# A change to a kernel

A Trainium2 kernel in Tile for eight cores. Each change is traced through the code before it is run; then its result is given, and at the end why.

## The inputs

From the reference program:

~~~python
kernel_name = 'mk_sandwich_d1_jaxref_r4_f4a655'
~~~

The reference program's inputs, by name, type and shape, before any split over the cores:

~~~text
L0_attn_x: bfloat16 [4, 1024, 256]
L0_attn_norm_w: bfloat16 [256]
L0_attn_in_proj_w: bfloat16 [256, 1024]
L0_attn_conv_w: bfloat16 [512, 1, 4]
L0_attn_dt_w: bfloat16 [512, 512]
L0_attn_dt_b: bfloat16 [512]
L0_attn_A_log: bfloat16 [512, 16]
L0_attn_B_w: bfloat16 [512, 16]
L0_attn_C_w: bfloat16 [512, 16]
L0_attn_D_skip: bfloat16 [512]
L0_attn_out_proj_w: bfloat16 [512, 256]
L0_ffn_gate_w: bfloat16 [256, 8]
L0_ffn_Wg: bfloat16 [8, 256, 704]
L0_ffn_Wu: bfloat16 [8, 256, 704]
L0_ffn_Wd: bfloat16 [8, 704, 256]
L0_ffn_Sg: bfloat16 [256, 352]
L0_ffn_Su: bfloat16 [256, 352]
L0_ffn_Sd: bfloat16 [352, 256]
~~~

## The kernel

This version passes the check below. Parts that the changes do not touch are left out, as marked.

~~~python
import contextlib
import concourse.bass as bass
import concourse.tile as tile
from concourse import mybir
from concourse.libnrt import (
    PhysicalAddress,
    TRN2_NUM_CORES_PER_NODE,
    get_dma_mask_from_physical,
    logical_to_physical_core_id,
)
from concourse.kernels.custom_comms.operand import DstId, remote_transfer
from concourse.masks import make_identity, make_upper_triangular
F32, F16, BF = mybir.dt.float32, mybir.dt.float16, mybir.dt.bfloat16
ACT = mybir.ActivationFunctionType
OP = mybir.AluOpType
# ... lines 16 to 27 stand in the diff
    return {
        "L0_attn_x": (("core_a", "core_b"), None, None),
        "L0_attn_dt_w": (None, "hbm"),
        "L0_attn_dt_b": ("hbm",),
        "L0_attn_A_log": ("hbm", None),
        "L0_attn_D_skip": ("hbm",),
    }
def core_at(arm, rank):
    base = arm.logical - arm.logical % 8
    return logical_to_physical_core_id((base + rank) % TRN2_NUM_CORES_PER_NODE, arm.node_id_4, trn_type="TRN2")
def kernel(tc, ins, outs):
    nc = tc.nc
    V, S, G, P, Y = nc.vector, nc.scalar, nc.gpsimd, nc.tensor, nc.sync
    I = {k.replace("L0_attn_", "").replace("L0_ffn_", ""): v for k, v in ins.items()}
    out = outs[0]
    pid = Y.partition_id()
    hh = Y.snap(pid % 2)
    own = Y.snap(hh * 256)
    oth = Y.snap(256 - hh * 256)
    es = contextlib.ExitStack()
    with es:
        es.enter_context(tc.manual_schedule(engines={ET.Activation, ET.DVE, ET.PE, ET.Pool, ET.SP}))
        cst = es.enter_context(tc.sbuf_pool(name="cst", bufs=1))
        big = es.enter_context(tc.sbuf_pool(name="big", bufs=1))
        st = es.enter_context(tc.sbuf_pool(name="st", bufs=4))
        dr = es.enter_context(tc.tile_pool(name="dr", bufs=1, space=bass.MemoryType.DRAM))
        pre_stack = contextlib.ExitStack()
        pre = pre_stack.enter_context(tc.sbuf_pool(name="pre", bufs=1))
        xin = pre.tile([128, 8, D], BF, name="xin")
# ... lines 57 to 59 left out
        cw = pre.tile([128, 4, 4], BF, name="cw")
        csrc = I["conv_w"][:, 0, :]
        wdt = pre.tile([128, 4, 256], BF, name="wdt")
        wbc = pre.tile([128, 4, 32], BF, name="wbc")
        wo = cst.tile([128, 4, 256], BF, name="wo")
        alog = pre.tile([128, 2, 16], BF, name="alog")
        S.dma_start(out=xin[:, 0:4, :], in_=xsrc[:, 0:4, :])
        S.dma_start(out=alog[:], in_=I["A_log"][:, :].rearrange("(k p) s -> p k s", p=128))
        HALF = ((0, own), (1, oth))
        for j, o in HALF:
            Y.dma_start(out=win[:, :, 512 + j * 256:512 + (j + 1) * 256], in_=wsrc[:, :, bass.ds(o + 512, 256)])
            Y.dma_start(out=win[:, :, j * 256:(j + 1) * 256], in_=wsrc[:, :, bass.ds(o, 256)])
            Y.dma_start(out=cw[:, 2 * j:2 * j + 2, :], in_=csrc[bass.ds(o, 256), :].rearrange("(k p) c -> p k c", p=128))
        nw = pre.tile([128, 2], BF, name="nw")
        S.dma_start(out=nw[:], in_=I["norm_w"][:].rearrange("(k p) -> p k", p=128))
        S.dma_start(out=xin[:, 4:8, :], in_=xsrc[:, 4:8, :])
        for j, o in HALF:
            sl = slice(2 * j, 2 * j + 2)
# ... lines 78 to 85 stand in the diff
        make_identity(nc, ident[:])
        nhalf = cst.tile([128, 8], F32, name="nhalf")
        G.memset(nhalf[:], -0.5)
        cwf = pre.tile([128, 4, 4], F32, name="cwf")
        cdg = pre.tile([128, 4, 4, 128], F16, name="cdg")
# ... lines 91 to 97 stand in the diff
        wu = big.tile([128, NE, 2, IM], BF, name="wu")
        sg = big.tile([128, 2, ISH], BF, name="sg")
        su = big.tile([128, 2, ISH], BF, name="su")
        sd = big.tile([128, 3, 256], BF, name="sd")
        gw = cst.tile([128, 2, 8], BF, name="gw")
        xo = cst.tile([128, NCH, D], BF, name="xo")
        def load_weights(part):
            if part == 0:
                for j, o in HALF:
                    Y.dma_start(out=wo[:, 2 * j:2 * j + 2, :], in_=I["out_proj_w"][bass.ds(o, 256), :].rearrange("(k p) c -> p k c", p=128))
                Y.dma_start(out=gw[:], in_=I["gate_w"][:, :].rearrange("(k p) e -> p k e", p=128))
                Y.dma_start(out=xo[:], in_=I["x"][0, :, :].rearrange("(c hf p) d -> hf p c d", hf=2, p=128)[bass.ds(hh, 1), :, :, :].rearrange("o p c d -> (o p) c d"))
                Y.dma_start(out=sg[:, :, 0:ISH], in_=I["Sg"][:, :].rearrange("(k p) i -> p k i", p=128))
                Y.dma_start(out=su[:, :, 0:ISH], in_=I["Su"][:, :].rearrange("(k p) i -> p k i", p=128))
                Y.dma_start(out=sd[:, 0:2, :], in_=I["Sd"][0:256, :].rearrange("(k p) d -> p k d", p=128))
                Y.dma_start(out=sd[0:96, 2, :], in_=I["Sd"][256:352, :])
            for e in range(2 * part, 2 * part + 2):
                Y.dma_start(out=wg[:, e, :, 0:IM], in_=I["Wg"][e].rearrange("(k p) i -> p k i", p=128))
                Y.dma_start(out=wu[:, e, :, 0:IM], in_=I["Wu"][e].rearrange("(k p) i -> p k i", p=128))
        ybuf = big.tile([128, 2, NCH, 2, HC], F16, name="ybuf")
        yrecv = big.tile([128, NCH, 2, HC], F16, name="yrecv")
        yown = big.tile([128, NCH, 2, HC], F16, name="yown")
        zT = big.tile([128, 2, 512], F16, name="zT")
        x1 = big.tile([128, NCH, D], F32, name="x1")
        zt = big.tile([128, NCH, D], F16, name="zt")
        mask = big.tile([128, NCH, 8], F16, name="mask")
        comb = big.tile([128, NCH, 8], F16, name="comb")
        posm = big.tile([128, NCH, 8], F16, name="posm")
        flag = big.tile([128, 1], mybir.dt.int32, name="flag")
        iota = cst.tile([128, CAP], F16, name="iota")
        G.iota(iota[:], pattern=[[1, CAP]], base=0, channel_multiplier=0, allow_small_or_imprecise_dtypes=True)
        upper = cst.tile([128, 128], F16, name="upper")
        make_upper_triangular(nc, upper[:], diag=False)
        ones = cst.tile([128, 128], F16, name="ones")
        G.memset(ones[:], 1.0)
        fin = big.tile([128, NCH, D], BF, name="fin")
        hv = V.snap(V.partition_id() % 2)
        def rstd_of(var_ap, eps, n, tag, mul=1.0):
            r = st.tile([128, n], F32, name=tag + str(n))
            V.tensor_scalar(out=r[:], in0=var_ap, scalar1=mul, scalar2=eps, op0=OP.mult, op1=OP.add)
            G.tensor_tensor(out=r[:], in0=r[:], in1=nhalf[:, 0:n], op=OP.pow)
            return r
        def stats(srcs, tag):
            n = len(srcs)
            mv = st.tile([128, n, 2], F32, name=f"mv{tag}{n}")
            s6 = st.tile([128, n, 6], F32, name=f"s6{tag}{n}")
            for i, s in enumerate(srcs):
                V.bn_stats(out=s6[:, i, :], in_=s)
            for i in range(n):
                V.bn_aggr(out=mv[:, i, :], in_=s6[:, i, :])
            return mv
# ... lines 149 to 152 left out
        def pair_exchange(c0, c1, name):
            dst = yrecv[:, c0:c1].rearrange("p c j t -> p (c j t)")
            with tc.collective(replica_groups=GROUPS, shared_outs=[dst], sems=1, stream=name) as tcc:
                for arm in tc.SwitchCoreId([ET.Pool], n=4 * TRN2_NUM_CORES_PER_NODE):
                    rank = arm.logical % 8
                    ph = core_at(arm, rank ^ 1)
# ... lines 159 to 167 left out
        pm = es.enter_context(tc.psum_pool(name="pm", bufs=2))
        pt = es.enter_context(tc.psum_pool(name="pt", bufs=2))
        py = es.enter_context(tc.psum_pool(name="py", bufs=1))
        def gate1(cs):
            ps = []
            for i, c in enumerate(cs):
                ptile = pm.tile([128, D], F32, name="px" if i % 2 else "pg")
                for k in range(4):
                    src = yown if k < 2 else yrecv
                    P.matmul(ptile[:], lhsT=src[:, c, k % 2, :], rhs=wo[:, k, :], start=(k == 0), stop=(k == 3))
                ps.append(ptile)
            n = len(cs)
            mv = stats([p[:] for p in ps], "o")
            r = rstd_of(mv[:, :, 1], 1e-5, n, "ro")
            if n > 1:
                nm = neg_mean_r(mv, r, n, "o")
            for i, c in enumerate(cs):
                if n > 1:
                    S.activation(out=x1[:, c, :], in_=ps[i][:], func=ACT.Identity, scale=r[:, i:i + 1], bias=nm[:, i:i + 1])
                else:
                    V.tensor_scalar(out=x1[:, c, :], in0=ps[i][:], scalar1=mv[:, i, 0:1], scalar2=r[:, i:i + 1], op0=OP.subtract, op1=OP.mult)
        def gate1b(cs):
            n = len(cs)
            V.tensor_tensor(out=x1[:, cs[0]:cs[0] + n, :], in0=x1[:, cs[0]:cs[0] + n, :], in1=xo[:, cs[0]:cs[0] + n, :], op=OP.add)
            mv = stats([x1[:, c, :] for c in cs], "z")
            r = rstd_of(mv[:, :, 1], 1e-5, n, "rz")
            return mv, r
        def gate2a(cs, mv, r):
            n = len(cs)
            pl = pm.tile([128, n, 8], F32, name="px")
            if n > 1:
                nm = neg_mean_r(mv, r, n, "z")
            for i, c in enumerate(cs):
                if n > 1:
                    S.activation(out=zt[:, c, :], in_=x1[:, c, :], func=ACT.Identity, scale=r[:, i:i + 1], bias=nm[:, i:i + 1])
                else:
                    V.tensor_scalar(out=zt[:, c, :], in0=x1[:, c, :], scalar1=mv[:, i, 0:1], scalar2=r[:, i:i + 1], op0=OP.subtract, op1=OP.mult)
                pz = pt.tile([128, 2, 128], F16, name="ptr")
                for k in range(2):
                    P.transpose(pz[:, k, :], zt[:, c, k * 128:(k + 1) * 128], ident[:])
                if n > 1:
                    S.activation(out=zT[:, :, c * 128:(c + 1) * 128], in_=pz[:], func=ACT.Copy)
                else:
                    V.tensor_copy(out=zT[:, :, c * 128:(c + 1) * 128], in_=pz[:])
                for k in range(2):
                    P.matmul(pl[:, i, :], lhsT=zT[:, k, c * 128:(c + 1) * 128], rhs=gw[:, k, :], start=(k == 0), stop=(k == 1))
            return pl
        def gate2b(cs, pl):
            n = len(cs)
            c0 = cs[0]
            sl = slice(c0, c0 + n)
# ... lines 219 to 224 left out
            pp = pm.tile([128, n, 8], F32, name="pg")
            for i, c in enumerate(cs):
                P.matmul(pp[:, i, :], lhsT=upper[:], rhs=mask[:, c, :], start=True, stop=(c == 0))
                for q in range(c):
                    P.matmul(pp[:, i, :], lhsT=ones[:], rhs=mask[:, q, :], start=False, stop=(q == c - 1))
            S.activation(out=lg[:], in_=lg[:], func=ACT.Exp)
            m2 = st.tile([128, n, 8], F32, name=f"m2{n}")
            V.tensor_scalar(out=m2[:], in0=mask[:, sl, :], scalar1=-NOSLOT, scalar2=NOSLOT, op0=OP.mult, op1=OP.add)
            V.tensor_tensor(out=posm[:, sl, :], in0=pp[:], in1=m2[:], op=OP.add)
            V.tensor_tensor(out=lg[:], in0=lg[:], in1=mask[:, sl, :], op=OP.mult)
            den = st.tile([128, n, 1], F32, name=f"den{n}")
            V.tensor_reduce(out=den[:], in_=lg[:], axis=mybir.AxisListType.X, op=OP.add)
            V.reciprocal(out=den[:], in_=den[:])
            V.tensor_tensor(out=comb[:, sl, :], in0=lg[:], in1=den[:].broadcast_to([128, n, 8]), op=OP.mult)
        def overflow_flag():
            pn = pm.tile([128, 8], F32, name="pg")
            for q in range(NCH):
                P.matmul(pn[:], lhsT=ones[:], rhs=mask[:, q, :], start=(q == 0), stop=(q == NCH - 1))
            mx = st.tile([128, 1], F32, name="mx")
            V.tensor_reduce(out=mx[:], in_=pn[:], axis=mybir.AxisListType.X, op=OP.max)
            V.tensor_scalar(out=flag[:], in0=mx[:], scalar1=CAP + 0.5, scalar2=None, op0=OP.is_gt)
        with tc.sbuf_pool(name="ph", bufs=1) as ph, tc.sbuf_pool(name="wk1", bufs=2) as wk, tc.sbuf_pool(name="w3", bufs=3) as w3, tc.sbuf_pool(name="wb", bufs=1) as wb:
# ... lines 247 to 262 stand in the diff
                n = hi - lo
                ptr = pt.tile([128, 2, n * 128], F16, name="ptr")
                for t in range(lo, hi):
                    xn = wk.tile([128, D], F16, name="xn")
                    V.tensor_scalar(out=xn[:], in0=xin[:, t, :], scalar1=mv[:, t - base, 0:1], scalar2=r2[:, t - base:t - base + 1], op0=OP.subtract, op1=OP.mult)
                    for k in range(2):
# ... lines 269 to 283 stand in the diff
                        P.matmul(px[:], lhsT=win[:, k, j * 128:(j + 1) * 128], rhs=xnT[:, k, t0:t0 + n], start=(k == 0), stop=(k == 1))
# ... lines 285 to 372 stand in the diff
                if j < 2:
                    for k in range(4):
                        V.tensor_scalar(out=cdg[:, j, k, :], in0=ident[:], scalar1=cwf[:, j, k:k + 1], scalar2=None, op0=OP.mult)
                else:
                    G.tensor_tensor(out=cdg[:, j], in0=ident[:].unsqueeze(1).broadcast_to([128, 4, 128]), in1=cwf[:, j, :].unsqueeze(2).broadcast_to([128, 4, 128]), op=OP.mult)
            for j in range(2):
# ... lines 379 to 451 stand in the diff
        wd = fw.tile([128, NE, 6, 256], BF, name="wd")
        pmat = fw.tile([128, NCH, NE * CAP], F16, name="pmat")
        pwt = fw.tile([128, NCH, NE * CAP], F16, name="pwt")
        NT = NE * CAP // 128
        pT = fw.tile([128, NT, 512], F16, name="pT")
        dS = fw.tile([128, NT, D], F16, name="dS")
        ovf = fw.tile([128, NCH, D], F16, name="ovf")
        hbs = fw.tile([128, 3, 512], BF, name="hbs")
        every = fw.tile([128, NCH, 7, D], BF, name="every")
        def build_p(t):
            pv = pmat[:, t, :].rearrange("p (e s) -> p e s", e=NE)
            for eng, a, b in ((V, 0, 2), (V, 2, NE)):
                eng.tensor_tensor(out=pv[:, a:b, :], in0=iota[:].unsqueeze(1).broadcast_to([128, b - a, CAP]),
                                  in1=posm[:, t, a:b].unsqueeze(2).broadcast_to([128, b - a, CAP]), op=OP.is_equal)
        def build_pw(t):
            pv = pmat[:, t, :].rearrange("p (e s) -> p e s", e=NE)
            wv = pwt[:, t, :].rearrange("p (e s) -> p e s", e=NE)
            G.tensor_tensor(out=wv, in0=pv, in1=comb[:, t, :].unsqueeze(2).broadcast_to([128, NE, CAP]), op=OP.mult)
        def glu(W1, W2, xk, n, dst, dims):
            ms = [(m, min(128, dims - m * 128)) for m in range((dims + 127) // 128)]
            per = 2 if 2 * n <= 512 else 1
            for a in range(0, len(ms), per):
                grp = ms[a:a + per]
                pg = pm.tile([128, per, n], F32, name="pg")
                pu = pm.tile([128, per, n], F32, name="px")
                for w, ps in ((W1, pg), (W2, pu)):
                    for i, (m, M) in enumerate(grp):
                        for k in range(2):
                            P.matmul(ps[0:M, i, :], lhsT=w[:, k, m * 128:m * 128 + M], rhs=xk(k), start=(k == 0), stop=(k == 1))
                sl = fk.tile([128, per, n], F32, name="sl" if n == CAP else "slw")
                full = [i for i, (m, M) in enumerate(grp) if M == 128]
                rest = [(i, M) for i, (m, M) in enumerate(grp) if M < 128]
                parts = ([(slice(0, len(full)), 128)] if full else []) + [(slice(i, i + 1), M) for i, M in rest]
                for si, M in parts:
                    S.activation(out=sl[0:M, si, :], in_=pg[0:M, si, :], func=ACT.Silu)
                    V.tensor_tensor(out=dst[0:M, a + si.start:a + si.stop, :], in0=sl[0:M, si, :], in1=pu[0:M, si, :], op=OP.mult)
        gate2b([0, 1, 2], plA)
        pair_exchange(3, 4, "pairB")
        build_p(0)
        glu(sg[:], su[:], lambda k: zT[:, k, 0:384], 384, hbs[:, :, 0:384], ISH)
        build_p(1)
        gate1([3])
        V.memset(wd[0:1, 0, 0, 0:1], 0.0)
        for e in range(NE):
            Y.dma_start(out=wd[:, e, 0:5, :], in_=I["Wd"][e, 0:640, :].rearrange("(k p) d -> p k d", p=128))
            Y.dma_start(out=wd[0:64, e, 5, :], in_=I["Wd"][e, 640:704, :])
        mvz, rz = gate1b([3])
        build_p(2)
        plB = gate2a([3], mvz, rz)
        gate2b([3], plB)
        build_p(3)
        overflow_flag()
        G.memset(ovf[:], 0.0)
        glu(sg[:], su[:], lambda k: zT[:, k, 384:512], 128, hbs[:, :, 384:512], ISH)
        for t in range(NCH):
            build_pw(t)
        def send(cc, t):
# ... lines 509 to 520 left out
            with tc.If(pid == 0):
                ov = out[:, t * 256:(t + 1) * 256, :].rearrange("b (hf p) d -> p hf b d", hf=2)
                Y.dma_start(out=ov[:, 0, 0], in_=fin[:, t, :])
                Y.dma_start(out=ov[:, 0, 1:4], in_=every[:, t, 1:7:2, :])
                Y.dma_start(out=ov[:, 1, 0:4], in_=every[:, t, 0:7:2, :])
        with tc.collective(replica_groups=GROUPS, shared_outs=[every[:]], sems=NCH, stream="fin") as cc:
            xgs, hbe = {}, {}
            def gather(e):
                px = pt.tile([128, 2, CAP], F32, name="ptr")
                for k in range(2):
                    for t in range(NCH):
                        P.matmul(px[:, k, :], lhsT=zt[:, t, k * 128:(k + 1) * 128], rhs=pmat[:, t, e * CAP:(e + 1) * CAP], start=(t == 0), stop=(t == NCH - 1))
                xgs[e] = fk.tile([128, 2, CAP], F16, name="xg")
                S.activation(out=xgs[e][:], in_=px[:], func=ACT.Copy)
            def expert(e):
                hbe[e] = fk.tile([128, 6, CAP], BF, name="hb")
                glu(wg[:, e], wu[:, e], lambda k: xgs[e][:, k, :], CAP, hbe[e], IM)
            def transp(j):
                ptp = pt.tile([128, 512], F16, name="ptr")
                for t in range(NCH):
                    P.transpose(ptp[:, t * 128:(t + 1) * 128], pwt[:, t, j * 128:(j + 1) * 128], ident[:])
                S.activation(out=pT[:, j, :], in_=ptp[:], func=ACT.Copy)
            def down(e):
                segs = [(0, 128), (128, 64)] if e % 2 == 0 else [(0, 64), (64, 128)]
                for s0, w in segs:
                    g = e * CAP + s0
                    j, o = g // 128, g % 128
                    if o == 0:
                        cur[0] = py.tile([128, D], F32, name=f"py{j % 2}")
                    pdn = cur[0]
                    for m in range(6):
                        K = min(128, IM - m * 128)
                        P.matmul(pdn[o:o + w, :], lhsT=hbe[e][0:K, m, s0:s0 + w], rhs=wd[0:K, e, m, :], start=(m == 0), stop=(m == 5))
                    if o + w == 128:
                        S.activation(out=dS[:, j, :], in_=pdn[:], func=ACT.Copy)
# ... lines 556 to 569 left out
            with tc.If(full > 0):
                cov = fw.tile([128, NCH, 8], F16, name="cov")
                V.tensor_scalar(out=cov[:], in0=posm[:], scalar1=CAP - 0.5, scalar2=None, op0=OP.is_gt)
                V.tensor_tensor(out=cov[:], in0=cov[:], in1=comb[:], op=OP.mult)
                combT = fw.tile([8, 512], F16, name="combT")
                pcT = pt.tile([8, 512], F16, name="ptr")
                for c in range(NCH):
                    P.transpose(pcT[:, c * 128:(c + 1) * 128], cov[:, c, :], ident[:])
                V.tensor_copy(out=combT[:], in_=pcT[:])
                sel = fw.tile([8, 8, 128], F16, name="sel")
                V.tensor_copy(out=sel[:], in_=ident[0:8, 0:8].unsqueeze(2).broadcast_to([8, 8, 128]))
                acc = [(py if t < 2 else pt).tile([128, D], F32, name=f"py{t}" if t < 2 else "ptr") for t in range(4)]
                for e in range(NE):
                    hb = fw.tile([128, 6, 512], BF, name="hbd")
                    xs = fw.tile([128, 2, 512], F16, name="xs")
                    pcb = pm.tile([128, 512], F32, name="px")
                    P.matmul(pcb[:], lhsT=sel[:, e, :], rhs=combT[:], start=True, stop=True)
                    V.tensor_tensor(out=xs[:], in0=zT[:], in1=pcb[:].unsqueeze(1).broadcast_to([128, 2, 512]), op=OP.mult)
                    for m in range(6):
                        M = min(128, IM - m * 128)
                        pg = pm.tile([128, 512], F32, name="pg")
                        pu = pm.tile([128, 512], F32, name="px")
                        for k in range(2):
                            P.matmul(pg[0:M], lhsT=wg[:, e, k, m * 128:m * 128 + M], rhs=zT[:, k, :], start=(k == 0), stop=(k == 1))
                        for k in range(2):
                            P.matmul(pu[0:M], lhsT=wu[:, e, k, m * 128:m * 128 + M], rhs=xs[:, k, :], start=(k == 0), stop=(k == 1))
                        sl = fw.tile([128, 512], F32, name="sld")
                        S.activation(out=sl[0:M], in_=pg[0:M], func=ACT.Silu)
                        V.tensor_tensor(out=hb[0:M, m, :], in0=sl[0:M], in1=pu[0:M], op=OP.mult)
                    for m in range(6):
                        M = min(128, IM - m * 128)
                        for t in range(4):
                            P.matmul(acc[t][:], lhsT=hb[0:M, m, t * 128:(t + 1) * 128], rhs=wd[0:M, e, m, :], start=(e == 0 and m == 0), stop=(e == NE - 1 and m == 5))
                for t in range(4):
                    V.tensor_copy(out=ovf[:, t, :], in_=acc[t][:])
            for t in range(NCH):
                po = pm.tile([128, D], F32, name="pg" if t % 2 else "px")
                P.matmul(po[:], lhsT=ident[:], rhs=ovf[:, t, :], start=True, stop=False)
                for m in range(3):
                    K = min(128, ISH - m * 128)
                    P.matmul(po[:], lhsT=hbs[0:K, m, t * 128:(t + 1) * 128], rhs=sd[0:K, m, :], start=False, stop=False)
                for j in range(NT):
                    P.matmul(po[:], lhsT=pT[:, j, t * 128:(t + 1) * 128], rhs=dS[:, j, :], start=False, stop=(j == NT - 1))
                mv = stats([po[:]], "f")
                r = rstd_of(mv[:, :, 1], 1e-5, 1, "rf")
                nm = neg_mean_r(mv, r, 1, "f")
# ... lines 616 to 619 left out
~~~

## The check

Each version is built for the chip and then run in the instruction-level simulator with its race detector on. The run must end, and the outputs must be finite and agree with the reference within bounds. A version can fail by a data race, a semaphore race, a deadlock, NaN or inf, wrong values, a read of memory that it has not written, or a refusal by the build. The simulator fills memory that was never written with NaN and refuses most reads of bytes that still belong to an earlier tile. Tile gives a tile its slot at its first write; tiles of one tag take their slots in the order in which the code first writes them, while other ready work may be reordered; a deadlock over slots is found when the kernel is built.

## Change 1, to the kernel above

~~~diff
--- before.py
+++ after.py
@@ -16,12 +16,9 @@
 GROUPS = [list(range(8))]
 ET = mybir.EngineType
 T, D, DI, NS, NE, IM, ISH = 1024, 256, 512, 16, 8, 704, 352
-CHUNKS = [(0, 256), (256, 256), (512, 256), (768, 256)]
-BLOCKS = [(256, 256), (512, 512)]
 TM = 256
 NCH = 4
 HC = 128
-PAD = 2
 CAP = 192
 NOSLOT = 1000.0
 def input_shard_spec():
@@ -78,8 +75,8 @@
             Y.dma_start(out=wbc[:, sl, 0:16], in_=I["B_w"][bass.ds(o, 256), :].rearrange("(k p) c -> p k c", p=128))
             Y.dma_start(out=wbc[:, sl, 16:32], in_=I["C_w"][bass.ds(o, 256), :].rearrange("(k p) c -> p k c", p=128))
             Y.dma_start(out=wdt[:, sl, :], in_=I["dt_w"][bass.ds(o, 256), :].rearrange("(k p) c -> p k c", p=128))
-        dtb = pre.tile([128, 2], BF, name="dtb")
-        Y.dma_start(out=dtb[:], in_=I["dt_b"][:].rearrange("(k p) -> p k", p=128))
+        dtb = pre.tile([1, 256], BF, name="dtb")
+        Y.dma_start(out=dtb[:], in_=I["dt_b"][:].rearrange("(o f) -> o f", o=1))
         dsk = pre.tile([128, 2], BF, name="dsk")
         Y.dma_start(out=dsk[:], in_=I["D_skip"][:].rearrange("(k p) -> p k", p=128))
         ident = cst.tile([128, 128], F16, name="ident")
@@ -91,7 +88,6 @@
         dskf = pre.tile([128, 2], F32, name="dskf")
         ddg = pre.tile([128, 2, 128], F16, name="ddg")
         nwf = pre.tile([128, 2], F32, name="nwf")
-        dtbf = pre.tile([128, 2], F32, name="dtbf")
         Aexp = pre.tile([128, 2, 16], F16, name="Aexp")
         adg = pre.tile([128, 2, NS, 128], F16, name="adg")
         wg = big.tile([128, NE, 2, IM], BF, name="wg")
@@ -247,16 +243,18 @@
             xnT = ph.tile([128, 2, T], F16, name="xnT")
             xi = ph.tile([128, 4, 4 + T], F16, name="xi")
             V.memset(xi[:, :, 0:4], 0.0)
-            abuf = [ph.tile([128, NS * (TM + PAD)], F16, name=f"a{j}") for j in range(2)]
-            bbuf = [ph.tile([128, NS * (TM + PAD)], F16, name=f"b{j}") for j in range(2)]
-            hlast = [ph.tile([128, NS, 1], F16, name=f"hl{j}") for j in range(2)]
-            def view(buf, n):
-                return buf[:, 0:NS * (n + PAD)].rearrange("p (s t) -> p s t", s=NS)
-            def set_pads(j, n, e):
-                e.memset(view(abuf[j], n)[:, :, 0:PAD], 0.0)
-                e.memset(view(bbuf[j], n)[:, :, 0:PAD], 0.0)
+            xc = ph.tile([128, 4, NCH, TM], F16, name="xc")
+            dts = ph.tile([128, 2, NCH, 3, HC], F16, name="dts")
+            us = ph.tile([128, 2, NCH, 2, HC], F16, name="us")
+            ucb = ph.tile([128, 2, NCH, HC], F16, name="ucb")
+            ones16 = ph.tile([16, 128], F32, name="ones16")
+            V.memset(ones16[:], 1.0)
+            ones1 = ph.tile([1, TM], BF, name="ones1")
+            V.memset(ones1[:], 1.0)
+            bcd = dr.tile([NCH, 32, TM], F16, name="bcd")
+            bbs, cbs, abs_, bus, hls = {}, {}, {}, {}, {}
             def norm_tiles(lo, hi):
-                mv = stats([xin[:, t, :] for t in range(lo, hi)], "p")
+                mv = stats([xin[:, t, :] for t in range(lo, hi)], f"p{lo}")
                 r2 = rstd_of(mv[:, :, 1], 1e-11, hi - lo, "rp", mul=1.0 + 1e-6)
                 return mv, r2
             def xn_tiles(lo, hi, base, mv, r2):
@@ -269,15 +267,10 @@
                         P.transpose(ptr[:, k, (t - lo) * 128:(t - lo + 1) * 128], xn[:, k * 128:(k + 1) * 128], ident[:])
                 for k in range(2):
                     S.activation(out=xnT[:, k, lo * 128:hi * 128], in_=ptr[:, k, :], func=ACT.Copy, scale=nwf[:, k:k + 1])
-            xc = ph.tile([128, 4, T], F16, name="xc")
-            dts = ph.tile([128, 2, T], F16, name="dts")
-            us = ph.tile([128, 2, T], F16, name="us")
-            bcd = dr.tile([NCH, 32, TM], F16, name="bcd")
-            bbs, cbs = {}, {}
-            def stage_b(t0, n):
+            def stage_b(t0, n, names):
                 for j in range(4):
-                    px = pm.tile([128, n], F32, name="px")
-                    pg = pm.tile([128, n], F32, name="pg")
+                    pg = pm.tile([128, n], F32, name=names[0])
+                    px = pm.tile([128, n], F32, name=names[1])
                     for k in range(2):
                         P.matmul(pg[:], lhsT=win[:, k, 512 + j * 128:512 + (j + 1) * 128], rhs=xnT[:, k, t0:t0 + n], start=(k == 0), stop=(k == 1))
                     for k in range(2):
@@ -285,88 +278,116 @@
                     sg_ = wk.tile([128, n], F32, name="sgate")
                     S.activation(out=sg_[:], in_=pg[:], func=ACT.Silu)
                     V.tensor_tensor(out=xi[:, j, 4 + t0:4 + t0 + n], in0=sg_[:], in1=px[:], op=OP.mult)
-            def stage_c(t0, n):
+            def stage_c(c, names):
+                t0 = c * TM
                 for j in range(4):
-                    pc = pm.tile([128, n], F32, name="px")
+                    pc = pm.tile([128, TM], F32, name=names[j % 2])
                     for k in range(4):
-                        P.matmul(pc[:], lhsT=cdg[:, j, k, :], rhs=xi[:, j, t0 + 1 + k:t0 + 1 + k + n], start=(k == 0), stop=(k == 3))
-                    S.activation(out=xc[:, j, t0:t0 + n], in_=pc[:], func=ACT.Copy)
-                pb = pm.tile([32, n], F32, name="pg")
+                        P.matmul(pc[:], lhsT=cdg[:, j, k, :], rhs=xi[:, j, t0 + 1 + k:t0 + 1 + k + TM], start=(k == 0), stop=(k == 3))
+                    S.activation(out=xc[:, j, c, :].rearrange("p (r k) -> p r k", r=2), in_=pc[:].rearrange("p (k r) -> p r k", r=2), func=ACT.Copy)
+                pb = pm.tile([32, TM], F32, name=names[0])
                 for k in range(4):
-                    P.matmul(pb[:], lhsT=wbc[:, k, :], rhs=xc[:, k, t0:t0 + n], start=(k == 0), stop=(k == 3))
-                bc = wk.tile([32, n], F16, name="bc")
+                    P.matmul(pb[:], lhsT=wbc[:, k, :], rhs=xc[:, k, c, :], start=(k == 0), stop=(k == 3))
+                pc = pm.tile([16, HC], F32, name=names[1])
+                for k in range(4):
+                    P.matmul(pc[:], lhsT=wbc[:, k, 16:32], rhs=xc[:, k, c, 0:HC], start=(k == 0), stop=(k == 3))
+                bc = wk.tile([32, TM], F16, name="bc")
                 S.activation(out=bc[:], in_=pb[:], func=ACT.Copy)
-                m = n // TM
-                c0 = t0 // TM
-                Y.dma_start(out=bcd[c0:c0 + m].rearrange("c s t -> s c t"), in_=bc[:].rearrange("s (c t) -> s c t", c=m))
+                Y.dma_start(out=bcd[c], in_=bc[:])
+                pr = wk.tile([16, HC], F32, name="pr")
+                V.tensor_tensor(out=pr[:], in0=bc[0:16, 0:HC], in1=pc[:], op=OP.mult)
+                return pr
             def bcast(c):
                 bbs[c] = wb.tile([128, NS, TM], F16, name="bb")
                 cbs[c] = wk.tile([128, NS, TM], F16, name="cb")
                 Y.dma_start(out=bbs[c][:], in_=bcd[c, 0:16, :].partition_broadcast(128))
                 Y.dma_start(out=cbs[c][:], in_=bcd[c, 16:32, :].partition_broadcast(128))
-            def stage_d_pe(t0, n, names):
-                pds = []
+            def stage_d(c, names, eng):
                 for j in range(2):
-                    pd = (py if names[j][1] == "y" else pm).tile([128, n], F32, name=names[j])
+                    pd = pm.tile([128, TM], F32, name=names[j])
                     for k in range(4):
-                        P.matmul(pd[:], lhsT=wdt[:, k, j * 128:(j + 1) * 128], rhs=xc[:, k, t0:t0 + n], start=(k == 0), stop=(k == 3))
-                    pds.append(pd)
-                return pds
-            def stage_d_act(t0, n, pds):
-                for j in range(2):
-                    S.activation(out=dts[:, j, t0:t0 + n], in_=pds[j][:], func=ACT.Softplus, bias=dtbf[:, j:j + 1])
-            def stage_u(t0, n):
-                V.tensor_tensor(out=us[:, :, t0:t0 + n], in0=dts[:, :, t0:t0 + n], in1=xc[:, 0:2, t0:t0 + n], op=OP.mult)
-            def exps(i, j):
-                n = CHUNKS[i][1]
-                a = view(abuf[j], n)
-                for s in range(0, NS, 2):
-                    pe = pt.tile([128, 2, n], F32, name="ptr")
-                    for q in range(2):
-                        P.matmul(pe[:, q, :], lhsT=adg[:, j, s + q, :], rhs=dts[:, j, i * TM:(i + 1) * TM], start=True, stop=True)
-                    S.activation(out=a[:, s:s + 2, PAD:], in_=pe[:], func=ACT.Exp, scale=-1.0)
-            def bmul(i, j, vs=11):
-                n = CHUNKS[i][1]
-                b = view(bbuf[j], n)
-                for e, lo, hi in ((V, 0, vs), (G, vs, NS)):
-                    if hi > lo:
-                        e.tensor_tensor(out=b[:, lo:hi, PAD:], in0=us[:, j, i * TM:(i + 1) * TM].unsqueeze(1).broadcast_to([128, hi - lo, n]), in1=bbs[i][:, lo:hi, :], op=OP.mult)
-                if i > 0:
-                    V.tensor_copy(out=b[:, :, PAD - 1:PAD], in_=hlast[j][:])
-            def scan(i, j, half):
-                n = CHUNKS[i][1]
-                w = 8 * (n + PAD)
-                sl = slice(half * w, (half + 1) * w)
-                V.tensor_tensor_scan(out=bbuf[j][:, sl], data0=abuf[j][:, sl], data1=bbuf[j][:, sl], initial=0.0, op0=OP.mult, op1=OP.add)
-                if i + 1 < len(CHUNKS):
-                    V.tensor_copy(out=hlast[j][:, half * 8:half * 8 + 8, :], in_=view(bbuf[j], n)[:, half * 8:half * 8 + 8, n + PAD - 1:n + PAD])
-            chs = {}
-            def cmul(i, j, half, gs):
-                n = CHUNKS[i][1]
-                h = view(bbuf[j], n)
-                ch = w3.tile([128, 8, n], F16, name="ch")
-                for e, lo, hi in ((G, 0, gs), (V, gs, 8)):
-                    if hi > lo:
-                        s0, s1 = half * 8 + lo, half * 8 + hi
-                        e.tensor_tensor(out=ch[:, lo:hi, :], in0=h[:, s0:s1, PAD:], in1=cbs[i][:, s0:s1, :], op=OP.mult)
-                chs[i, j, half] = ch
-            def ysum(i, j):
-                t0, n = CHUNKS[i]
-                pyt = py.tile([128, n], F32, name=f"py{j}")
-                P.matmul(pyt[:], lhsT=ddg[:, j, :], rhs=xc[:, j, t0:t0 + n], start=True, stop=False)
+                        P.matmul(pd[:], lhsT=wdt[:, k, j * 128:(j + 1) * 128], rhs=xc[:, k, c, :], start=(k == 0), stop=False)
+                    P.matmul(pd[:], lhsT=dtb[0:1, j * 128:(j + 1) * 128], rhs=ones1[:], start=False, stop=True)
+                    sp = wk.tile([128, TM], F32, name="sp")
+                    S.activation(out=sp[:], in_=pd[:], func=ACT.Abs)
+                    S.activation(out=sp[:], in_=sp[:], func=ACT.Exp, scale=-1.0)
+                    S.activation(out=sp[:], in_=sp[:], func=ACT.Ln, bias=1.0)
+                    V.scalar_tensor_tensor(out=dts[:, j, c, 0:2, :].rearrange("p r k -> p (r k)"), in0=pd[:], scalar=0.0, in1=sp[:], op0=OP.max, op1=OP.add)
+                eng.tensor_tensor(out=dts[:, :, c, 2, :], in0=dts[:, :, c, 0, :], in1=dts[:, :, c, 1, :], op=OP.add)
+            def stage_u(c, pr, name):
+                V.tensor_tensor(out=us[:, :, c].rearrange("p j r k -> p j (r k)"), in0=dts[:, :, c, 0:2, :].rearrange("p j r k -> p j (r k)"), in1=xc[:, 0:2, c, :], op=OP.mult)
+                pcb = pm.tile([128, HC], F32, name=name)
+                P.matmul(pcb[:], lhsT=ones16[:], rhs=pr[:], start=True, stop=True)
+                V.tensor_tensor(out=ucb[:, :, c, :], in0=us[:, :, c, 0, :], in1=pcb[:].unsqueeze(1).broadcast_to([128, 2, HC]), op=OP.mult)
+            def exps(u, s0, s1):
+                i, j = u // 2, u % 2
+                if s0 == 0:
+                    abs_[u] = w3.tile([128, 3, NS, HC], F16, name="ab")
+                for s in range(s0, s1):
+                    pe = pt.tile([128, 3, HC], F32, name="ptr")
+                    P.matmul(pe[:].rearrange("p r k -> p (r k)"), lhsT=adg[:, j, s, :], rhs=dts[:, j, i].rearrange("p r k -> p (r k)"), start=True, stop=True)
+                    S.activation(out=abs_[u][:, :, s, :], in_=pe[:], func=ACT.Exp, scale=-1.0)
+            def bmul(u, s0=0, s1=NS):
+                i, j = u // 2, u % 2
+                if s0 == 0:
+                    bus[u] = wb.tile([128, 2, NS, HC], F16, name="bu")
+                for r in range(2):
+                    V.tensor_tensor(out=bus[u][:, r, s0:s1, :], in0=us[:, j, i, r, :].unsqueeze(1).broadcast_to([128, s1 - s0, HC]), in1=bbs[i][:, s0:s1, r * HC:(r + 1) * HC], op=OP.mult)
+            def tmul(u, s0=0, s1=NS):
+                V.tensor_tensor(out=bus[u][:, 0, s0:s1, :], in0=bus[u][:, 0, s0:s1, :], in1=abs_[u][:, 1, s0:s1, :], op=OP.mult)
+            def first(u, s0=0, s1=NS):
+                if u >= 2:
+                    if s0 == 0:
+                        hls[u, "p"] = wk.tile([128, NS, 1], F16, name="hp")
+                    V.tensor_tensor(out=hls[u, "p"][:, s0:s1, :], in0=abs_[u][:, 2, s0:s1, 0:1], in1=hls[u - 2][:, s0:s1, :], op=OP.mult)
+                V.memset(abs_[u][:, 2, s0:s1, 0:1], 0.0)
+            pbs = {}
+            def bb(u, q):
+                px = pm.tile([128, 4, HC], F32, name="px")
+                pf = px[:].rearrange("p s k -> p (s k)")
+                ss = slice(4 * q, 4 * q + 4)
+                P.matmul(pf, lhsT=ident[:], rhs=bus[u][:, 1, ss, :].rearrange("p s k -> p (s k)"), start=True, stop=False)
+                if u >= 2:
+                    P.matmul(px[:, :, 0:1], lhsT=ident[:], rhs=hls[u, "p"][:, ss, :], start=False, stop=False)
+                P.matmul(pf, lhsT=ident[:], rhs=bus[u][:, 0, ss, :].rearrange("p s k -> p (s k)"), start=False, stop=True)
+                pbs[u, q] = pf
+            def scan(u, q):
+                ap = abs_[u][:, 2, 4 * q:4 * q + 4, :].rearrange("p s k -> p (s k)")
+                V.tensor_tensor_scan(out=ap, data0=ap, data1=pbs[u, q], initial=0.0, op0=OP.mult, op1=OP.add)
+                if q == 3 and u < 2 * NCH - 2:
+                    hls[u] = wk.tile([128, NS, 1], F16, name=f"hl{u % 2}")
+                    V.tensor_copy(out=hls[u][:], in_=abs_[u][:, 2, :, HC - 1:HC])
+            def gmul(u, eng, s0=0, s1=NS):
+                eng.tensor_tensor(out=abs_[u][:, 0, s0:s1, :], in0=abs_[u][:, 0, s0:s1, :], in1=cbs[u // 2][:, s0:s1, 0:HC], op=OP.mult)
+            def ceven(u, eng, s0=0, s1=NS):
+                a = abs_[u]
+                if u < 2:
+                    eng.memset(a[:, 0, s0:s1, 0:1], 0.0)
+                else:
+                    eng.tensor_tensor(out=a[:, 0, s0:s1, 0:1], in0=a[:, 0, s0:s1, 0:1], in1=hls[u - 2][:, s0:s1, :], op=OP.mult)
+                eng.tensor_tensor(out=a[:, 0, s0:s1, 1:HC], in0=a[:, 0, s0:s1, 1:HC], in1=a[:, 2, s0:s1, 0:HC - 1], op=OP.mult)
+            def codd(u, s0=0, s1=NS):
+                V.tensor_tensor(out=abs_[u][:, 1, s0:s1, :], in0=abs_[u][:, 2, s0:s1, :], in1=cbs[u // 2][:, s0:s1, HC:TM], op=OP.mult)
+            def ysum(u):
+                c, j = u // 2, u % 2
+                pyt = py.tile([128, TM], F32, name=f"py{j}")
+                P.matmul(pyt[:], lhsT=ddg[:, j, :], rhs=xc[:, j, c, :], start=True, stop=False)
+                P.matmul(pyt[:, 0:HC], lhsT=ident[:], rhs=ucb[:, j, c, :], start=False, stop=False)
                 for s in range(NS):
-                    P.matmul(pyt[:], lhsT=ident[:], rhs=chs[i, j, s // 8][:, s % 8, :], start=False, stop=(s == NS - 1))
-                for q in range(n // 128):
-                    t = t0 + q * 128
-                    S.activation(out=ybuf[:, (t // 128) % 2, t // 256, j, :], in_=pyt[:, q * 128:(q + 1) * 128], func=ACT.Copy)
+                    P.matmul(pyt[:].rearrange("p (r k) -> p r k", r=2), lhsT=ident[:], rhs=abs_[u][:, 0:2, s, :], start=False, stop=(s == NS - 1))
+                for q in range(2):
+                    S.activation(out=ybuf[:, q, c, j, :].rearrange("p (k r) -> p r k", r=2), in_=pyt[:].rearrange("p (r q k) -> p q r k", r=2, q=2)[:, q], func=ACT.Copy)
             for q in range(14):
                 warm = pm.tile([128, 512], F32, name="px" if q % 2 else "pg")
                 P.matmul(warm[:], lhsT=ident[:], rhs=ident[:].unsqueeze(1).broadcast_to([128, 4, 128]), start=True, stop=True)
+            NLE = "natural_log_exp_and_others"
             mv0, r0 = norm_tiles(0, 4)
+            S.preload_act_table_set(NLE)
             S.activation(out=Aexp[:], in_=alog[:], func=ACT.Exp)
             junk = st.tile([128, 8], F32, name="junk")
             S.activation(out=junk[:], in_=nhalf[:], func=ACT.Silu)
             V.tensor_copy(out=nwf[:], in_=nw[:])
+            mv1, r1 = norm_tiles(4, 8)
             xn_tiles(0, 2, 0, mv0, r0)
             V.tensor_copy(out=cwf[:], in_=cw[:])
             for j in range(4):
@@ -379,73 +400,77 @@
                 for q in range(2):
                     G.tensor_tensor(out=adg[:, j, q * 8:q * 8 + 8], in0=ident[:].unsqueeze(1).broadcast_to([128, 8, 128]),
                                     in1=Aexp[:, j, q * 8:q * 8 + 8].unsqueeze(2).broadcast_to([128, 8, 128]), op=OP.mult)
-            stage_b(0, 256)
-            xn_tiles(2, 4, 0, mv0, r0)
-            stage_c(0, 256)
+            stage_b(0, 256, ("pg", "px"))
+            S.preload_act_table_set(NLE)
+            pr0 = stage_c(0, ("px", "pg"))
             bcast(0)
-            pds0 = stage_d_pe(0, 256, ("py0", "py1"))
-            stage_b(256, 256)
-            for j in range(2):
-                G.memset(view(abuf[j], TM)[:, :, 0:PAD], 0.0)
-                G.memset(view(bbuf[j], TM)[:, :, 0:PAD], 0.0)
-            V.tensor_copy(out=dtbf[:], in_=dtb[:])
-            stage_d_act(0, 256, pds0)
-            stage_u(0, 256)
+            stage_d(0, ("pg", "px"), V)
+            stage_u(0, pr0, "pg")
             load_weights(0)
             load_weights(1)
-            exps(0, 0)
+            exps(0, 0, 8)
+            xn_tiles(2, 4, 0, mv0, r0)
+            exps(0, 8, 16)
+            xn_tiles(4, 6, 4, mv1, r1)
+            xn_tiles(6, 8, 4, mv1, r1)
             V.tensor_copy(out=dskf[:], in_=dsk[:])
             for j in range(2):
                 V.tensor_scalar(out=ddg[:, j, :], in0=ident[:], scalar1=dskf[:, j:j + 1], scalar2=None, op0=OP.mult)
-            bmul(0, 0, 8)
-            last = NCH - 1
-            for i in range(NCH):
-                exps(i, 1)
-                scan(i, 0, 0)
-                scan(i, 0, 1)
-                bmul(i, 1)
-                if i == 0:
-                    mv1, r1 = norm_tiles(4, 8)
-                    stage_c(256, 256)
-                    stage_d_act(256, 256, stage_d_pe(256, 256, ("pg", "pg")))
-                if i == 1:
-                    stage_b(512, 512)
-                    stage_c(512, 512)
-                    stage_d_act(512, 512, stage_d_pe(512, 512, ("pg", "pg")))
-                if i < last:
-                    bcast(i + 1)
-                    if i > 0:
+            for q in range(2):
+                bmul(0, 8 * q, 8 * q + 8)
+                tmul(0, 8 * q, 8 * q + 8)
+                first(0, 8 * q, 8 * q + 8)
+            gmul(0, G)
+            U = 2 * NCH
+            for u in range(U):
+                i = u // 2
+                more = u + 1 < U
+                bb(u, 0)
+                bb(u, 1)
+                scan(u, 0)
+                if more:
+                    exps(u + 1, 0, 4)
+                bb(u, 2)
+                scan(u, 1)
+                if more:
+                    exps(u + 1, 4, 8)
+                bb(u, 3)
+                scan(u, 2)
+                scan(u, 3)
+                if u < U - 1:
+                    ceven(u, G)
+                if more:
+                    exps(u + 1, 8, 16)
+                    bmul(u + 1)
+                    tmul(u + 1)
+                    first(u + 1)
+                if u == 0:
+                    stage_b(256, 256, ("pg", "pg"))
+                    stage_b(512, 512, ("pg", "pg"))
+                    S.preload_act_table_set(NLE)
+                if u in (0, 2, 4):
+                    c = i + 1
+                    pr = stage_c(c, ("pg", "pg"))
+                    bcast(c)
+                    stage_d(c, ("pg", "pg"), G)
+                    stage_u(c, pr, "pg")
+                    if u > 0:
                         load_weights(i + 1)
-                if i > 0:
-                    ysum(i - 1, 1)
-                if i < last:
-                    cmul(i, 0, 0, 8)
-                    cmul(i, 0, 1, 8)
-                    scan(i, 1, 0)
-                    exps(i + 1, 0)
-                    ysum(i, 0)
-                    scan(i, 1, 1)
-                    if i < 2:
-                        stage_u(*BLOCKS[i])
-                    if i == 0:
-                        xn_tiles(4, 6, 4, mv1, r1)
-                        xn_tiles(6, 8, 4, mv1, r1)
-                    bmul(i + 1, 0)
-                    cmul(i, 1, 0, 8)
-                    cmul(i, 1, 1, 8)
-                else:
+                if u > 0:
+                    ysum(u - 1)
+                if more:
+                    codd(u)
+                    gmul(u + 1, G)
+                if u == 6:
                     pair_exchange(0, 3, "pairA")
-                    gate1([0, 1, 2])
-                    cmul(i, 0, 1, 0)
-                    cmul(i, 0, 0, 8)
-                    mvz, rz = gate1b([0, 1, 2])
-                    scan(i, 1, 0)
-                    ysum(i, 0)
-                    plA = gate2a([0, 1, 2], mvz, rz)
-                    cmul(i, 1, 0, 8)
-                    scan(i, 1, 1)
-                    cmul(i, 1, 1, 0)
-                    ysum(i, 1)
+            gate1([0, 1, 2])
+            u = U - 1
+            ceven(u, G, 10, 16)
+            ceven(u, V, 0, 10)
+            codd(u)
+            ysum(u)
+            mvz, rz = gate1b([0, 1, 2])
+            plA = gate2a([0, 1, 2], mvz, rz)
         pre_stack.close()
         fw = es.enter_context(tc.sbuf_pool(name="fw", bufs=1))
         fk = es.enter_context(tc.sbuf_pool(name="fk", bufs=2))
~~~

### Trace

1. The hunks, in order.
 - Constants: `CHUNKS`, `BLOCKS` and `PAD` go.
 - `dtb` becomes one row, `[1, 256]`; `dtbf` goes.
 - `abuf`, `bbuf` and `hlast` go. `xc`, `dts`, `us` are reshaped to even/odd halves, and `ucb`, `ones16`, `ones1` are added. `stats` gets the tags `p0` and `p4`.
 - `stage_b` and `stage_c` take tag names; `stage_c` de-interleaves `xc` and makes `pr`.
 - `stage_d` builds softplus from Abs, Exp and Ln. `stage_u` adds `ucb`.
 - `exps`, `bmul`, `tmul`, `first`, `bb`, `scan`, `gmul`, `ceven`, `codd`, `ysum` are a scan over pairs of time steps. Tags: `ab` (w3, 3 slots), `bu` (wb, 1), `hp`, `hl0`, `hl1` (wk, 2), `px`, `pg`, `ptr`, `py0`, `py1`.
 - The main schedule runs `u` from 0 to 7, then the tail.

2. Algebra of the scan. With pair index k, h_odd[k] = (a_e·a_o)·h_odd[k-1] + a_o·b_e + b_o. Plane 2 of `abs_` is exp of the summed dt, `tmul` forms a_o·b_e, and `bb` adds both terms through `ident`. `first` zeroes the first factor of each state and moves the carry into `hp`, which `bb` adds at `px[:, :, 0:1]`. The even output is C_e·a_e·h_odd[k-1] (`gmul`, `ceven`) plus u_e·ΣB·C (`ucb`). That matches the recurrence.

3. Interleaving. `xc` is written as `p r k` from `p (k r)`. In `ysum`, `(r q k)` with q=2 has k=64, and the target `(k r)` gives t = 2(64q+k)+r, which lies in half q. The order is restored.

4. Carry slots. Are `hls[u-2]` bytes reused too early? `hls[0]` and `hls[2]` hold the two `hl0` slots. `hls[4]` reuses the slot of `hls[0]`; its readers `first(2)` and `ceven(2)` come at u=1 and u=2, before `scan(4, 3)`. The last copies are u=4 and 5 (`u < 2 * NCH - 2`), read by u=6 and 7.

5. `ab`, three slots. `exps(u + 1, 0, 4)` needs `abs_[u-2]` released. Its last reader is `ysum(u-2)`, written in trip u-1. At u=2 that is `ysum(0)` in trip 1; at u=6, `ysum(4)` in trip 5. No cycle.

6. `bu` and `bb`, one slot each. `bmul(u + 1)` follows all four `bb(u, q)`. `bcast(1)` at u=0 follows `bmul(1)`, the last reader of `bbs[0]`. `bcast(2)` at u=2 follows `bmul(3)`. `cbs[2]` at u=2 takes the slot of `cbs[0]`, last read by `codd(1)` at u=1. Closed.

7. PSUM. Tags `px` and `pg` take 4 banks, `ptr` 2, `py0` and `py1` 2: eight. `pe` is 3·128·4 = 1536 B, within a bank. With `names=("pg","pg")`, `stage_b` holds two `pg` slots and each is read before the next j. `bb(u, 2)` waits on `scan(u, 0)`, already ahead on Vector. In `bb`, `start=True` covers 512 columns first, so the later adds find their bits set. The same holds for `pyt`.

8. Operands. The Trainium skill's PSUM page allows VectorE one tensor input from PSUM. `scan` has `pbs`, `stage_d` has `pd`, `stage_u` has `pcb`, and the `pr` product has `pc`: one each. GpSimd works only on `dts`, `abs_`, `cbs` and `hls`, all SBUF. `ones16` and `pr` are both F32 with K=16; `dtb` and `ones1` are both BF with K=1. Softplus as max(x,0)+ln(1+exp(-|x|)) is right and finite.

9. Reads before writes. `stage_c(1)` reads `xi` up to index 516, and `stage_b(256, 256)` writes 260 to 515. `stage_c(0)` ends at 259, also written. `xn_tiles` covers all eight tiles before the loop. `pair_exchange(0, 3)` follows `ysum(5)`, the last of chunks 0 to 2. Nothing is missing.

10. Space, since the new tags are large. Bytes per partition while `ph` is open:
 - `pre`: xin 4096, win 4096 (its declaration is left out; its indices reach 2×1024 BF), cdg 4096, adg 8192, wdt 2048, ddg 512, dtb 512, the small ones 608: 24,160.
 - `big`: wg and wu 45,056; sg, su and sd 4352; ybuf 4096; yrecv, yown and zT 6144; x1 4096; zt 2048; fin 2048; small 224: 68,064.
 - `cst`: 5312.
 - `ph`: xnT 4096, xi 8224, xc 8192, dts 6144, us 4096, ucb 2048, ones16 512, ones1 512: 33,824.
 - `w3`: ab 12,288 × 3 = 36,864.
 - `wb`: 8192 + 8192 = 16,384.
 - `wk`: cb 16,384, sgate 4096, sp 2048, xn, bc and pr 1024 each, hp, hl0 and hl1 192: 25,792.
 These sum to 210,400.

11. `st` with four buffers per tag. In padded bytes the printed tags are r 192, mv 224, s6 480, junk 32, and m2, den and mx 224: 1152, times four 4608. The total is 215,008. The tags for `lg` and for `neg_mean_r` stand in left-out lines and can only add.

12. The limit. The Trainium skill's SBUF page gives 224 KiB active less 16 KiB of DMA-descriptor scratch, about 208 KiB, or 212,992 B. The sum is over by about 2 KB. Is padding the cause? Without it `st` is 776·4 = 3104 and the rest shrinks by about 130, giving about 213,370, still some 380 B over before `lg`.

13. Does the same count admit the earlier version? There `ph` was 61,792, `w3` 12,288, `wb` 8192, `wk` 23,552, `pre` 23,712, and `st` about 4100 from printed tags. With `big` and `cst` that is about 207,000, which fits. So the count agrees with the passing code, and the growth of about 8 KB crosses the line. `pre_stack.close()` comes only after the `ph` block, so `pre` does not free its room in time. `ones1` and `dtb` occupy one partition but reserve their bytes on all of them.

14. Weighing. The recurrence, slots, PSUM groups and operands close; the riskiest access is `scan` in place over `abs_` plane 2, closed by `ceven` and `codd` reading only after it. What remains is the SBUF total, met at build on every schedule. The margin is small, and rests on 208 KiB being the enforced limit and on each pool keeping its full extent. The forecast is a refusal for lack of SBUF space, with real doubt.

Verdict before the run: the build refuses it (chance of passing: 46 in 100).

### Result

The version was refused by the build.

~~~text
ValueError: Not enough space for pool "wb" with 16 kb per partition, max_allocated=0 in MemoryType.SB. There was 12.5 kb per partition left
Pool allocated at kernel.py:271
~~~

## Trying a fix

Steps 10 to 13 of the trace already found this shortage, with "wb" the last pool opened. Its 16 kb are `bb` and `bu`, 8192 B each; 12.5 kb remain, so 3.5 kb must go. Sharing the `sgate` slots with `sp` frees 2048 B, and moving `fin`, seemingly unused before `send`, frees 2048 B.

~~~diff
--- before.py
+++ after.py
@@ -127,5 +127,4 @@
         ones = cst.tile([128, 128], F16, name="ones")
         G.memset(ones[:], 1.0)
-        fin = big.tile([128, NCH, D], BF, name="fin")
         hv = V.snap(V.partition_id() % 2)
         def rstd_of(var_ap, eps, n, tag, mul=1.0):
@@ -309,5 +308,5 @@
                         P.matmul(pd[:], lhsT=wdt[:, k, j * 128:(j + 1) * 128], rhs=xc[:, k, c, :], start=(k == 0), stop=False)
                     P.matmul(pd[:], lhsT=dtb[0:1, j * 128:(j + 1) * 128], rhs=ones1[:], start=False, stop=True)
-                    sp = wk.tile([128, TM], F32, name="sp")
+                    sp = wk.tile([128, TM], F32, name="sgate")
                     S.activation(out=sp[:], in_=pd[:], func=ACT.Abs)
                     S.activation(out=sp[:], in_=sp[:], func=ACT.Exp, scale=-1.0)
@@ -475,4 +474,5 @@
         fw = es.enter_context(tc.sbuf_pool(name="fw", bufs=1))
         fk = es.enter_context(tc.sbuf_pool(name="fk", bufs=2))
+        fin = fw.tile([128, NCH, D], BF, name="fin")
         wd = fw.tile([128, NE, 6, 256], BF, name="wd")
         pmat = fw.tile([128, NCH, NE * CAP], F16, name="pmat")
~~~

The patch frees 4096 B against a shortage of about 3584 B, so some 512 B stay spare. Both users of `sgate` are filled on Scalar and consumed on Vector in the same program order, so the shared slots close no cycle. After `pre` and `ph` close, `fw` has room for 2048 B more. The risks are a left-out early use of `fin`, rounding in the message, and a race or wrong value that the space error hid. Chance of passing: 77 in 100.

The patched version passed the check.

The run confirms that the freed space is enough for the build and that this program passes the check; the patched version was not run on a chip. The patch cures the fault, since two of the three edits free memory. No run tested either saving alone, but neither 2048 B covers the shortage by itself. That `fin` is unused before `send` was a guess at left-out lines. `sp` and `sgate` give up separate slots, so `stage_b` and `stage_d` may wait on each other's buffers.

## Why change 1 failed

The rule is that all the pools open at once must together fit in a partition. In the earlier kernel a one-tag "wb" and a smaller `ch` in "w3" protected that budget. Dropping `abuf`, `bbuf` and `hlast` gave back 33,088 B of "ph". The larger `dts` and the new `ucb`, `ones16` and `ones1` took 5120 of it, and `ab` and `bu` more than the rest.

On a chip. The build refuses this version, so no program exists and nothing reaches a chip.

The trace in hindsight. The forecast was right, and steps 10 to 12 decided it. The trace put the excess at 2016 B from printed tags, 1568 B less than the run showed. That difference is likely mostly left-out tags, such as those of step 11. The result settles the doubt about the margin, and the patched version shows that 4096 B are enough. Step 10 took `win` from its indices because its declaration is left out.

Step 8: "GpSimd works only on `dts`, `abs_`, `cbs` and `hls`" is false: it also works on `r`, `nhalf`, `cdg` and `adg`, all SBUF. Step 9: "up to index 516" is false; the last index read is 256 + 1 + 3 + 255 = 515, inside the written range.

To carry over. When a change adds or enlarges tiles, such as the three-slot `ab` or the one-slot `bu`, add up slots times bytes for every pool open at once, here including `pre`, and compare the largest such total with the per-partition limit.
